# Conditioned rotary attention block with routed low-rank experts and feed-forward

A Trainium2 kernel in raw Bass, and a series of changes to it. Each change is traced through the code, then its result is given.

The kernel runs 1024 rows as G = 4 groups of N = 256 columns through conditioning, Q, K and V projections, rotary embedding, masked softmax attention, a router with low-rank experts and a Gelu feed-forward. The wq, wk, wv and wo weights are loaded into `raw` buffers; ScalarE copies each into an F32R high part, VectorE (Pool for wo) subtracts to get the low part, and `mm3` sums three products. PSUM is divided into rings A, S and F of 2, 2 and 4 banks, and every result has a number in a ring that `wait_free`, `wait_full` and `wait_read` turn into counts on the bank's semaphores. Each engine has its own queue in the block, and only semaphores order the queues. Several buffers are reused: `raw["wq"]` is a view of `pbd[:, 0]`, and the last tile's probabilities are written into `kbd`.

## The inputs

The reference program's inputs, by name, type and shape:

~~~text
x: float32 [32, 32, 512]
itok_B_0_30: int32 [32]
itok_B_0_7: int32 [32]
L0_cond_weights: float32 [32, 32, 32]
L0_attn_wq: float32 [512, 512]
L0_attn_wk: float32 [512, 512]
L0_attn_wv: float32 [512, 512]
L0_attn_wo: float32 [512, 512]
L0_cond2_W: float32 [512, 512]
L0_cond2_Wr: float32 [8, 512]
L0_cond2_A: float32 [8, 16, 512]
L0_cond2_B: float32 [8, 512, 16]
L0_ffn_up: float32 [16, 32, 128]
L0_ffn_down: float32 [16, 128, 32]
L0_ffn_perm: int32 [512]
~~~

## The kernel

This version passes the check below. Parts that the changes do not touch are left out, as marked.

~~~python
from contextlib import ExitStack
import numpy as np
import concourse.bass as bass
from concourse import mybir
F32 = mybir.dt.float32
F32R = mybir.dt.float32r
I32 = mybir.dt.int32
U32 = mybir.dt.uint32
BF16 = mybir.dt.bfloat16
ALU = mybir.AluOpType
ACT = mybir.ActivationFunctionType
AX_X = mybir.AxisListType.X
P = 128
B, T, D = 32, 32, 512
NH, HD = 32, 16
E, R = 8, 16
FH, FD, FM = 16, 32, 128
LANG_BIAS, SCALING = 5.0, 2.0
KC = D // P
TILES = B * T // P
BT = P // T
GT = 2
G = TILES // GT
N = GT * P
HC = P // HD
HG = HC // 2
XS = 2
MASKED = -1.0e30
_AT = {}
_W = 0
# ... lines 31 to 34 left out
CW = _W
# ... lines 36 to 38 left out
    def put(name, v):
        c[:, _AT[name][0]:_AT[name][1]] = v
# ... lines 41 to 55 left out
def build(nc, x, xT, who, wcond, wq, wk, wv, wo, w2b, wr, wa, up, down, perm, consts, cols, rows, out):
    ctx = ExitStack()
    with ctx:
        def sb(name, shape, dt=F32):
            return ctx.enter_context(nc.sbuf_tensor(name, shape, dt))
        def sem(name):
            return ctx.enter_context(nc.semaphore(name))
        WT = {n: sb(f"{n}T", [P, 2, KC, D], F32R) for n in ("wq", "wk", "wv", "wo", "w2")}
# ... lines 64 to 92 left out
        def rows_of(tile):
            return tile.rearrange("p (c k) -> p c k", c=KC)
        act0, act1 = (act[:, r, :, :, :].rearrange("p a b n -> p (a b n)") for r in range(2))
        pbd0 = pbd[:, 0, :, :, :].rearrange("p b c d -> p (b c d)")
        raw = {"wq": rows_of(pbd0), "wk": rows_of(act0), "wv": rows_of(act1), "wo": rows_of(act0)}
        rot_odd = x2[:, 2:4, :]
        kbd1 = kbd[:, 1, :, :, :].rearrange("p c b k -> p (c b k)")
        WB = D + P
# ... lines 101 to 103 left out
        seq_rows = kr[0:B, :, :].rearrange("p c n -> p (c n)")
        attn = xc
        col_no = xs[:, 0, 0, :]
        unperm, y2 = WT["wq"][:, 0, :, :], xc
        def rot_of(g, i):
            return rot_odd if g == 0 and i % 2 else rot[:, :, :]
        def ropes_to(g, i):
            return 4 * g + i if g else min(i + 1, 3)
        kbd_pbd = [kbd[:, i, :, :, :].rearrange("p c b k -> p (c b k)").rearrange("p (h b t) -> p h b t", b=BT, t=T)
                   for i in range(2)]
        def pbd_of(g, t, i):
            return kbd_pbd[i] if (g, t) == (G - 1, 1) else pbd[:, i, :, :, :]
        def pT(i):
            return pr[:, (i - 1) % 5, :, :]
# ... lines 118 to 124 left out
        def cut(*shape):
            n = int(np.prod(shape))
            v = small[:, _s[0]:_s[0] + n]
            _s[0] += n
            return v if len(shape) == 1 else v.rearrange("p (a b) -> p a b", a=shape[0])
# ... lines 130 to 137 left out
        def con(name):
            return cst[:, _AT[name][0]:_AT[name][1]]
        ident = con("ident")
        BANKS = {"A": 2, "S": 2, "F": 4}
        rings = {r: [ctx.enter_context(nc.psum_tensor(f"ps_{r}{i}", [P, 512], F32)) for i in range(n)]
# ... lines 143 to 145 left out
        def A(g, k):
            return "A", 8 * g + k
        def S_at(g):
            return 8 * g - 2 if g else 0
        def S_scores(g, i):
            if g == G - 1:
                return ("A", 8 * G + i) if i < 2 else ("S", S_at(g) + i - 2)
            return "S", S_at(g) + i
        def PVi(g, t):
            if g == G - 1:
                return "A", 8 * G + 2 + t
            return "S", S_at(g) + 4 + (2 if g else 1) * t
        def S_down(g, h):
            if g + 1 < G - 1:
                return "S", S_at(g + 1) + 5 + 2 * h
            return "S", S_at(G - 1) + 2 * (g - (G - 2)) + 2 + h
        F_AT = {}
        def f_fill(*names):
            for name in names:
                F_AT[name] = len(F_AT)
        f_fill(("w2", 0), ("w2", 1), ("w2", 2), ("b", 0), ("w2", 3))
        def f_ffn(g):
            f_fill((g, "LR"), (g, "LH"), (g, "W", 0), (g, "LT"))
            if g + 1 < G:
                f_fill((g, "W", 1))
            f_fill((g, "GTR"))
            f_fill(*((g, "UP", r, j) for r in range(2) for j in range(4)))
        for _g in range(G):
            if _g:
                f_ffn(_g - 1)
            f_fill((_g, "WO", 0), (_g, "WO", 1))
        f_ffn(G - 1)
        f_fill((G - 1, "UN", 0), (G - 1, "UN", 1))
        def Fi(*name):
            return "F", F_AT[name]
        def Wi(g, i):
            return ("A", 8 * G + 4) if (g, i) == (G - 1, 1) else Fi(g, "W", i)
        def Y_chunk(c):
            return ("A", 8 * G + 5) if c == KC - 1 else S_down(G - 1, c // 2)
        def vz_of(g, t):
            return vz[:, (GT * g + t) % 3, :, :]
        def prep(name, k=0):
            return Fi(name, k)
        def wait_rope(eng, g, i):
            if (g, i) == (0, 3):
                eng.wait_ge(roped_v, 1)
            else:
                eng.wait_ge(roped, ropes_to(g, i))
        def wait_kbd(eng, g, t, c):
            s = (kbd_v, kbd_p)[c % 2] if g else (kbd_p, kbd_v)[c // 2]
            eng.wait_ge(s, 4 * g + 2 * t + (c // 2 if g else c % 2) + 1)
        COND, Q, K_, V = 0, 2, 4, 6
        def bank(item):
            r, n = item
            return rings[r][n % BANKS[r]]
        def half_of(part, r):
            return xc[:, part, :, :].rearrange("p c (t r n) -> p c t r n", t=GT, r=2)[:, :, :, r, :]
        def by_half(item):
            return bank(item)[:, :].rearrange("p (c t n) -> p c t n", c=KC, t=GT)
        def wait_free(eng, item):
            r, n = item
            if n >= BANKS[r]:
                eng.wait_ge(free[r][n % BANKS[r]], n // BANKS[r])
        def wait_full(eng, item):
            r, n = item
            eng.wait_ge(full[r][n % BANKS[r]], n // BANKS[r] + 1)
        def wait_read(eng, item):
            r, n = item
            eng.wait_ge(free[r][n % BANKS[r]], n // BANKS[r] + 1)
        W_AT = {"wq": 0, "wk": 2, "wv": 4, "wo": 6, "a": 8}
        def wait_w(eng, name, n=2):
            if name == "wo":
                eng.wait_ge(wo_lo, n)
            else:
                eng.wait_ge(w_lo, W_AT[name] + n - (2 if name == "a" else 0))
        def wait_scored(eng, n):
            tile, c = n // KC, n % KC
            if c == KC - 1:
                wait_full(eng, S_scores(tile // GT, 2 * (tile % GT) + 1))
            else:
                eng.wait_ge(scored, (KC - 1) * tile + c + 1)
        def wait_pv(eng, n):
            tile, c = n // 4, n % 4
            if c == 3:
                wait_full(eng, PVi(tile // GT, tile % GT))
            else:
                eng.wait_ge(pv_done, 3 * tile + c + 1)
        def s_full(item):
            return full[item[0]][item[1] % BANKS[item[0]]]
        def s_free(item):
            return free[item[0]][item[1] % BANKS[item[0]]]
        d_x = [sem(f"d_x{g}") for g in range(G)]
        d_cst, d_ids, d_permc = sem("d_cst"), sem("d_ids"), sem("d_permc")
        d_w = {n: sem(f"d_{n}") for n in ("wq", "wk", "wv", "wo", "w2b", "a", "r")}
        d_seq, d_rows = sem("d_seq"), sem("d_rows")
        d_wq2 = sem("d_wq2")
        d_xt = [sem(f"d_xt{g}") for g in range(G)]
        d_x1 = [sem(f"d_x1_{g}") for g in range(G)]
        d_up, d_dn, d_wgs, d_wg = sem("d_up"), sem("d_dn"), sem("d_wgs"), [sem(f"d_wg{t}") for t in range(GT)]
        w_hi, w_lo, wo_lo = sem("w_hi"), sem("w_lo"), sem("wo_lo")
        d_out = [sem(f"d_out{g}") for g in range(G)]
# ... lines 247 to 261 left out
        pbd_zero, pbd_a, pv_done = sem("pbd_zero"), sem("pbd_a"), sem("pv_done")
        pbd_v, pbd_p, kbd_zero = sem("pbd_v"), sem("pbd_p"), sem("kbd_zero")
        o_hi = sem("o_hi")
        x1_hi, x1_low = sem("x1_hi"), sem("x1_low")
        gstep, gex_ready = sem("gstep"), sem("gex_ready")
        gap, gexp = sem("gap"), sem("gexp")
        hg_hi, hg_ready = sem("hg_hi"), sem("hg_ready")
        x_d = x.rearrange("(g t b) c d -> g (b c) t d", g=G, t=GT)
        out_d = out.rearrange("(g c p) n -> g p c n", g=G, p=P)
        w_d = {"wq": wq, "wk": wk, "wv": wv, "wo": wo}
        block = ctx.enter_context(nc.Block())
        @block.sync
        def _(sp):
            def load_x(g):
                sp.dma_start(xs[:, g % XS, :, :], x_d[g]).then_inc(d_x[g], 16)
            def load_xt(g):
                sp.dma_start(xt[:, g % 2, :, :], xT[g]).then_inc(d_xt[g], 16)
            def load_w(name):
                sp.dma_start(raw[name], w_d[name].rearrange("(c p) k -> p c k", p=P)).then_inc(d_w[name], 16)
            sp.dma_start(cst[:, :], consts).then_inc(d_cst, 16)
            wq_rows = wq.rearrange("(c p) k -> p c k", p=P)
            load_x(0)
            sp.dma_start(raw["wq"][:, 0:2, :], wq_rows[:, 0:2, :]).then_inc(d_w["wq"], 16)
            sp.wait_ge(d_wg[0], 16)
            sp.dma_start(raw["wq"][:, 2:4, :], wq_rows[:, 2:4, :]).then_inc(d_wq2, 16)
            sp.wait_ge(d_wg[1], 16)
            load_w("wk")
            load_w("wv")
            sp.wait_ge(d_seq, 16)
            sp.dma_start(rows, seq_rows).then_inc(d_rows, 16)
            load_x(1)
            sp.wait_ge(d_rows, 16)
            sp.dma_start(wg[:, GT:TILES, :],
                         rows.rearrange("(t b) (c d) -> (b c) t d", b=BT, c=T)[:, GT:TILES, :]).then_inc(d_wgs, 16)
            wait_w(sp, "wk")
            load_w("wo")
            sp.dma_start(raw_a, wa.rearrange("(c p) k -> p c k", p=P)).then_inc(d_w["a"], 16)
            sp.dma_start(upw[:, :, :], up).then_inc(d_up, 16)
            sp.dma_start(dn[:, :, :], down).then_inc(d_dn, 16)
            sp.dma_start(rT[:, :, :], wr.rearrange("(c p) k -> p c k", p=P)).then_inc(d_w["r"], 16)
            for r in range(2):
                wait_full(sp, A(0, COND + r))
            load_x(2)
            load_xt(0)
            wait_full(sp, prep("w2", KC - 1))
            load_xt(1)
            for r in range(2):
                wait_full(sp, A(1, COND + r))
            load_x(3)
            for r in range(2):
                wait_full(sp, A(2, COND + r))
            sp.dma_start(col_no, cols).then_inc(d_cols, 16)
            for g in range(G - 1):
                for i in range(2):
                    wait_read(sp, Fi(g, "WO", i))
                sp.dma_start(out_d[g], xt[:, g % 2, :, :]).then_inc(d_x1[g], 16)
                if g + 2 < G:
                    sp.wait_ge(d_x1[g], 16)
                    sp.wait_ge(x1_low, 2 * g + 2)
                    wait_full(sp, Fi(g, "LR"))
                    load_xt(g + 2)
            for i in range(2):
                at = slice(2 * i, 2 * i + 2)
                wait_read(sp, Fi(G - 1, "UN", i))
                sp.dma_start(out_d[G - 1][:, at, :], xt[:, (G - 1) % 2, at, :]).then_inc(d_out[G - 1], 16)
            for g in range(G):
                sp.wait_ge(d_out[g], 16 * KC if g < G - 1 else 16 * 2)
        @block.gpsimd
        def _(pool):
            pool.memset(vz[:, :, :, :], 0.0).then_inc(vz_zero, 1)
            def cond_rows(t):
                pool.indirect_dma_start(out=wg[:, t, :], out_offset=None,
                                        in_=wcond.rearrange("s c d -> (s c) d"),
                                        in_offset=bass.IndirectOffsetOnAxis(ap=idx[:, t:t + 1], axis=0)
                                        ).then_inc(d_wg[t], 16)
            def cond_seqs():
                pool.indirect_dma_start(out=seq_rows, out_offset=None,
                                        in_=wcond.rearrange("s c d -> s (c d)"),
                                        in_offset=bass.IndirectOffsetOnAxis(
                                            ap=ids[0:B, 2, 0:1].bitcast(U32), axis=0)
                                        ).then_inc(d_seq, 16)
            def perm_rows():
                for c in range(KC):
                    pool.indirect_dma_start(out=raw_w2b[c], out_offset=None, in_=w2b,
                                            in_offset=bass.IndirectOffsetOnAxis(
                                                ap=permc[:, c:c + 1].bitcast(U32), axis=0)
                                            ).then_inc(d_w["w2b"], 16)
            def rope(g, i):
                dst = (qr, kr)[i // 2][:, 2 * (i % 2):2 * (i % 2) + 2, :].rearrange("p c (b d) -> p (c b) d", d=T)
                rv = rot_of(g, i).rearrange("p c (b d) -> p (c b) d", d=T)
                pool.wait_ge(rot_shuf, ropes_to(g, i))
                pool.tensor_tensor(rv, rv, con("sin").unsqueeze(1).to_broadcast([P, 2 * N // T, T]),
                                   ALU.mult).then_inc(rot_sin, 1)
                pool.wait_ge(rot_sin, ropes_to(g, i))
                wait_read(pool, A(g, (Q, K_)[i // 2] + i % 2))
                pool.tensor_tensor(dst, dst, rv, ALU.add).then_inc(roped, 1)
            def k_blocks(g, t, c):
                n = 8 * g + 4 * t + c
# ... lines 360 to 370 left out
            def kbd_zeros(t):
                wait_full(pool, S_scores(G - 1, 2 * t + 1))
                pool.memset(kbd[:, t, :, :, :], 0.0).then_inc(kbd_zero, 1)
            def wo_los():
                for h in range(2):
                    rows = slice(2 * h, 2 * h + 2)
                    pool.wait_ge(w_hi, W_AT["wo"] + h + 1)
                    pool.tensor_tensor(WT["wo"][:, 1, rows, :], raw["wo"][:, rows, :],
                                       WT["wo"][:, 0, rows, :].bitcast(F32), ALU.subtract).then_inc(wo_lo, 1)
            def add_rows(g, *cs):
                if cs[0] == 0:
                    pool.wait_ge(rows_ready, G - 1)
                    pool.wait_ge(d_x1[g], 16)
                for c in cs:
                    wait_read(pool, S_down(g, c // 2))
                    pool.indirect_dma_start(out=out, out_offset=bass.IndirectOffsetOnAxis(
                                                ap=row_at[:, g, c:c + 1], axis=0),
                                            in_=y[:, c, :], in_offset=None, compute_op=ALU.add
                                            ).then_inc(d_out[g], 16)
            def probs_half(i):
                pool.wait_ge(normed, 4 * G)
                pool.wait_ge(d_out[G - 3], 16 * KC)
                if i:
                    pool.wait_ge(pbd_p, 2 * i)
                pool.wait_ge(turned, 4 * (G - 1) + i + 3)
                pool.wait_ge(kbd_zero, i + 1)
                for b in range(2, BT):
                    at = slice(T * b, T * b + T)
                    pool.tensor_copy(pbd_of(G - 1, 1, i)[at, :, b, :], pT(2 + i)[at, :, :]).then_inc(pbd_p, 1)
            def norm(g, i):
                n = 4 * g + i
                pool.wait_ge(recip, n + 1)
                pool.tensor_tensor(pr[:, i, :, :], pr[:, i, :, :],
                                   mx[:, i, :].unsqueeze(2).to_broadcast([P, NH // 2, T]),
                                   ALU.mult).then_inc(normed, 1)
# ... lines 406 to 411 left out
            pool.wait_ge(d_permc, 16)
            pool.wait_ge(d_w["wk"], 16)
            perm_rows()
            for i in range(3):
                rope(0, i)
            for t in range(GT):
                for c in range(2):
                    k_blocks(0, t, c)
            wait_w(pool, "wq")
            pool.memset(pbd[:, 0, :, :, :], 0.0).then_inc(pbd_zero, 1)
            for g in range(G):
# ... lines 423 to 438 left out
                else:
                    probs_half(0)
                    probs_half(1)
                    pool.wait_ge(pbd_p, 4)
                    add_rows(g - 1, 0, 1, 2, 3)
                if g + 2 == G:
# ... lines 445 to 450 left out
                    kbd_zeros(1)
                elif g and more:
                    add_rows(g - 1, 0, 1, 2, 3)
        @block.tensor
        def _(pe):
            def mm3(dst, hi_l, lo_l, hi_r, lo_r, start, stop, skip=False):
                pe.matmul(dst, hi_l, hi_r, start=start, stop=False, skip_group_check=skip)
                pe.matmul(dst, hi_l, lo_r, start=False, stop=False, skip_group_check=skip)
                return pe.matmul(dst, lo_l, hi_r, start=False, stop=stop, skip_group_check=skip)
            def prep_w2(k):
                it = prep("w2", k)
# ... lines 462 to 471 left out
            def cond(g, t):
# ... lines 473 to 478 left out
                for c in range(KC):
                    for r, it in enumerate(its):
                        rows = slice(P // 2 * r, P // 2 * r + P // 2)
                        at = P * c + P // 2 * t
                        last = pe.matmul(bank(it)[:, at:at + P // 2], xs[rows, g % XS, t, P * c:P * c + P],
                                         wbd[rows, t, :, :], start=True, stop=True, skip_group_check=True)
                        if t == GT - 1 and c == KC - 1:
                            last.then_inc(s_full(it), 1)
            def qk(g, name, first, i):
                W = WT[name]
                if name == "wq" and i == 0:
                    for r in range(2):
                        wait_read(pe, A(g, COND + r))
                it = A(g, first + i)
                wait_free(pe, it)
                for k in range(KC):
                    if g == 0 and i == 0 and k % 2 == 0:
                        wait_w(pe, name, k // 2 + 1)
                    for h in range(2):
                        c = 2 * i + h
                        last = mm3(bank(it)[:, N * h:N * h + N],
                                   W[:, 0, k, P * c:P * c + P], W[:, 1, k, P * c:P * c + P],
                                   xc[:, 0, k, :], xc[:, 1, k, :], h == 0 and k == 0, h == 1 and k == KC - 1,
                                   skip=True)
                last.then_inc(s_full(it), 1)
            def v(g, t):
                it = A(g, V + t)
                wait_free(pe, it)
                W = WT["wv"]
                for k in range(KC):
                    last = mm3(bank(it)[:, :], xc[:, 0, k, P * t:P * t + P], xc[:, 1, k, P * t:P * t + P],
                               W[:, 0, k, :], W[:, 1, k, :], k == 0, k == KC - 1)
                last.then_inc(s_full(it), 1)
            def scores(g, t):
                its = [S_scores(g, 2 * t + r) for r in range(2)]
                if g == 0 and t == 0:
                    pe.wait_ge(mask_ready, 3)
                for it in its:
                    wait_free(pe, it)
                for r, it in enumerate(its):
                    rows = slice(P // 2 * r, P // 2 * r + T)
                    pe.matmul(bank(it)[:, :], ident_b[rows, :, :],
                              mask_b[rows, :].unsqueeze(1).to_broadcast([T, NH // 2, T]),
                              start=True, stop=False, skip_group_check=True)
                wait_rope(pe, g, 3)
                for c in range(KC):
                    wait_kbd(pe, g, t, c)
                    for b in range(BT):
                        at = P * t + T * b
                        for r in range(2):
                            rows = slice(P // 2 * r, P // 2 * r + P // 2)
                            last = pe.matmul(bank(its[r])[T * b:T * b + T, P * c:P * c + P],
                                             qr[rows, c, at:at + T], kbd[rows, t, c, b, :], start=False, stop=True,
                                             skip_group_check=True)
                            if c == KC - 1 and b == BT - 1:
                                last.then_inc(s_full(its[r]), 1)
                    if c < KC - 1:
                        last.then_inc(scored, 1)
            def pv(g, t, c):
                it = PVi(g, t)
                if c == 0:
                    wait_free(pe, it)
                    wait_read(pe, A(g, V + t))
                n = 8 * g + 4 * t + c
                if (g, t) == (G - 1, 1):
                    pe.wait_ge(pbd_v, c // 2 + 1)
                    pe.wait_ge(pbd_p, 2 * (c // 2) + 2)
                else:
                    pe.wait_ge(pbd_a, n // 2 + 1)
                for e in range(2):
                    for j in range(4):
                        last = pe.matmul(bank(it)[32 * j:32 * j + 32, P * c:P * c + P],
                                         vz_of(g, t)[:, 4 * c + j, HD * e:HD * e + 2 * HD],
                                         pbd_of(g, t, c // 2)[:, HC * (c % 2) + 2 * j + e, :, :],
                                         start=(e == 0), stop=(e == 1), skip_group_check=True)
                last.then_inc(pv_done if c < KC - 1 else s_full(it), 1)
            def wo_proj(g, i):
                it = Fi(g, "WO", i)
                wait_free(pe, it)
                for t in range(GT):
                    wait_read(pe, PVi(g, t))
                W, o = WT["wo"], attn
                for h in range(2):
                    c = 2 * i + h
# ... lines 563 to 567 left out
            def router(g):
                it = Fi(g, "LR")
                wait_free(pe, it)
                for i in range(2):
                    wait_read(pe, Fi(g, "WO", i))
                for k in range(KC):
                    last = pe.matmul(bank(it)[T * k:T * k + T, 0:N], rT[:, k, :], xt[:, g % 2, k, :],
                                     start=True, stop=True, skip_group_check=True)
                last.then_inc(s_full(it), 1)
            def lora_down(g, i):
                it = Fi(g, "LH")
                if i == 0:
                    wait_free(pe, it)
# ... lines 581 to 586 left out
            def turn_logits(g):
                it = Fi(g, "LT")
                wait_free(pe, it)
                wait_read(pe, Fi(g, "LR"))
                for t in range(GT):
                    last = pe.matmul(bank(it)[:, E * t:E * t + E], lg[:, P * t:P * t + P], con("pick"),
                                     start=True, stop=True)
                last.then_inc(s_full(it), 1)
            def turn_gates(g):
                it = Fi(g, "GTR")
                wait_free(pe, it)
                pe.wait_ge(gex_ready, g + 1)
# ... lines 599 to 602 left out
            def experts_base(g, c, ks=range(KC)):
                it = Wi(g, c // 2)
                if c % 2 == 0 and ks[0] == 0:
                    wait_free(pe, it)
                W, h = WT["w2"], c % 2
                for k in ks:
                    mm3(bank(it)[:, N * h:N * h + N], W[:, 0, k, P * c:P * c + P], W[:, 1, k, P * c:P * c + P],
                        x1[:, 0, k, :], x1[:, 1, k, :], h == 0 and k == 0, False, skip=True)
            def experts_lora(g, i):
                it = Wi(g, i)
# ... lines 613 to 661 left out
            qk(0, "wk", K_, 1)
            pe.wait_ge(d_w["w2b"], 16 * KC)
            for k in range(KC - 1):
                prep_w2(k)
# ... lines 666 to 674 left out
            for g in range(G):
# ... lines 676 to 753 left out
                if g == 0:
                    wait_read(pe, prep("w2", KC - 1))
                    wait_read(pe, prep("b"))
                    wait_w(pe, "a", 1)
                    pe.wait_ge(d_w["r"], 16)
                    pe.wait_ge(d_up, 16)
                    pe.wait_ge(d_dn, 16)
# ... lines 761 to 782 left out
            for i in range(2):
                unpermute(0, 0, i, first=True)
                unpermute(1, 0, i)
            wait_read(pe, S_down(G - 1, 0))
            for i in range(2):
                unpermute(0, 1, i)
                unpermute(1, 1, i)
            for i in range(2):
                pe.wait_ge(y_hi, 2)
                unpermute(2, 0, i)
                pe.wait_ge(y_hi, 3)
                unpermute(3, 0, i)
                pe.wait_ge(y_low, 1)
                unpermute(2, 1, i)
                pe.wait_ge(y_low, 2)
                unpermute(3, 1, i, last=True)
        @block.scalar
        def _(sc):
            def copy(dst, src):
                return sc.activation(dst, src, ACT.Copy)
            def w_his(name, src, dst, landed, halves=(0, 1)):
                for h, got in enumerate(landed):
                    if h not in halves:
                        continue
                    if got is not None:
                        sc.wait_ge(got, 16)
                    rows = slice(KC // len(landed) * h, KC // len(landed) * h + KC // len(landed))
                    copy(dst[:, 0, rows, :], src[:, rows, :]).then_inc(w_hi, 1)
            def blocks(g):
                sc.wait_ge(d_wgs, 16)
                for r in range(2):
                    wait_full(sc, A(g - 1, COND + r))
                for b in range(2):
                    i = sc.activation(wbd[:, :, b, :], wg[:, GT * g:GT * g + GT, :], ACT.Copy,
                                      scale=con("pair")[:, b:b + 1])
                i.then_inc(wbd_ready, 1)
            def turned_hi(it, dst):
                wait_full(sc, it)
                copy(dst, bank(it)[:, :]).then_inc(prep_hi, 1)
            def cond_hi(g, r):
                it = A(g, COND + r)
                wait_full(sc, it)
                sc.activation(half_of(0, r), by_half(it), ACT.Copy).then_inc(xc_hi, 1)
            def v_out(g, t):
                it = A(g, V + t)
                if g == 0 and t == 0:
                    sc.wait_ge(vz_zero, 1)
                if GT * g + t >= 3:
                    wait_full(sc, PVi(*divmod(GT * g + t - 3, GT)))
                wait_full(sc, it)
                dst = vz_of(g, t).rearrange("p q (s f) -> p q s f", f=HD)[:, :, 0:3:2, :]
                copy(dst, bank(it)[:, :].rearrange("p (q s f) -> p q s f", s=2, f=HD)).then_inc(s_free(it), 1)
            def exp(g, i):
                wait_read(sc, S_scores(g, i))
                sc.activation(pr[:, i, :, :], pr[:, i, :, :], ACT.Exp, scale=float(HD) ** -0.5
                              ).then_inc(exped, 1)
            def gate_exp(g):
                sc.wait_ge(gap, g + 1)
                sc.activation(odds, odds, ACT.Exp).then_inc(gexp, 1)
            def gelu_table(g):
                sc.activation(unused[:, g:g + 1], con("pos"), ACT.Gelu)
            def h_out(g):
                it = Fi(g, "LH")
                wait_full(sc, it)
                copy(hs, bank(it)[:, 0:N]).then_inc(s_free(it), 1)
            def probs_block(g, t, i):
# ... lines 849 to 857 left out
                last.then_inc(pbd_a, 1)
            def split_hi(it, dst, s):
                wait_full(sc, it)
                copy(dst, bank(it)[:, :].rearrange("p (c n) -> p c n", n=dst.shape[-1])).then_inc(s, 1)
            def gelu(g, r):
                for j in range(4):
                    it = Fi(g, "UP", r, j)
                    wait_full(sc, it)
                    if g and j == 0:
                        wait_full(sc, S_down(g - 1, r))
                    sc.activation(act[:, r, j, :, :], bank(it)[:, :].rearrange("p (h n) -> p h n", h=2), ACT.Gelu
                                  ).then_inc(s_free(it), 1)
            def x2_out(g, i):
                it = Wi(g, i)
                wait_full(sc, it)
                copy(x2[:, 2 * i:2 * i + 2, :], bank(it)[:, :].rearrange("p (c n) -> p c n", n=N)
                     ).then_inc(s_free(it), 1)
            def y_out(g, i):
                it = S_down(g, i)
                wait_full(sc, it)
                if g:
# ... lines 879 to 881 left out
            def y_his(i):
                wait_full(sc, Fi(G - 1, "WO", 1))
                split_hi(S_down(G - 1, i), y2[:, 0, 2 * i:2 * i + 2, :], y_hi)
            def y_hi_chunk(c):
                it = Y_chunk(c)
                wait_full(sc, it)
                copy(y2[:, 0, c, :], bank(it)[:, 0:N]).then_inc(y_hi, 1)
            def o_out(g, t):
                if g + 1 < G:
                    wait_full(sc, A(g + 1, V + t))
                split_hi(PVi(g, t), attn[:, 0, :, P * t:P * t + P], o_hi)
            def x1_out(g, i):
                wait_read(sc, Fi(g, "WO", i))
                copy(x1[:, 0, 2 * i:2 * i + 2, :], xt[:, g % 2, 2 * i:2 * i + 2, :]).then_inc(x1_hi, 1)
            sc.dma_start(ids[:, :, :], who).then_inc(d_ids, 16)
            sc.dma_start(permc[:, :], perm).then_inc(d_permc, 16)
            w_his("wq", raw["wq"], WT["wq"], (d_w["wq"], d_wq2), (0,))
            cond_hi(0, 0)
            cond_hi(0, 1)
            w_his("wq", raw["wq"], WT["wq"], (d_w["wq"], d_wq2), (1,))
            w_his("wk", raw["wk"], WT["wk"], (d_w["wk"], None))
            w_his("wv", raw["wv"], WT["wv"], (d_w["wv"], None))
            blocks(1)
            for k in range(KC - 1):
                turned_hi(prep("w2", k), WT["w2"][:, 0, k, :])
            turned_hi(prep("b"), bT[:, 0, :])
            w_his("wo", raw["wo"], WT["wo"], (d_w["wo"], None))
            v_out(0, 0)
            turned_hi(prep("w2", KC - 1), WT["w2"][:, 0, KC - 1, :])
            exp(0, 0)
            v_out(0, 1)
            exp(0, 1)
            cond_hi(1, 0)
            cond_hi(1, 1)
            w_his("a", raw_a, aT, (d_w["a"],))
            for g in range(G):
                more = g + 1 < G
# ... lines 919 to 985 left out
        def _(ve):
            steps = [0]
            def step(ins):
                steps[0] += 1
                ins.then_inc(setup, 1)
                ve.wait_ge(setup, steps[0])
            def split_lo(it, hi, lo, s_hi, n_hi):
                ve.wait_ge(s_hi, n_hi)
                src = bank(it)[:, 0:hi.free_size()]
                if len(hi.shape) == 3:
                    src = src.rearrange("p (c n) -> p c n", n=hi.shape[-1])
                wait_full(ve, it)
                ve.tensor_tensor(lo, src, hi.bitcast(F32), ALU.subtract).then_inc(s_free(it), 1)
            def w_los(name, src, dst, n, halves=(0, 1)):
                for h in halves[:n]:
                    rows = slice(KC // n * h, KC // n * h + KC // n)
                    ve.wait_ge(w_hi, W_AT[name] + h + 1)
                    ve.tensor_tensor(dst[:, 1, rows, :], src[:, rows, :], dst[:, 0, rows, :].bitcast(F32),
                                     ALU.subtract).then_inc(w_lo, 1)
            def w2_los(*ks):
                for k in ks:
                    split_lo(prep("w2", k), WT["w2"][:, 0, k, :], WT["w2"][:, 1, k, :], prep_hi,
                             k + 1 if k < KC - 1 else KC + 1)
            def cond_lo(g, r):
                it = A(g, COND + r)
                ve.wait_ge(xc_hi, GT * g + r + 1)
                wait_full(ve, it)
                ve.tensor_tensor(half_of(1, r), by_half(it), half_of(0, r).bitcast(F32), ALU.subtract
                                 ).then_inc(s_free(it), 1)
            def first_blocks(t):
                ve.wait_ge(d_wg[t], 16)
                for b in range(2):
                    i = ve.tensor_scalar(wbd[:, t, b, :], wg[:, t, :], con("pair")[:, b:b + 1], None, ALU.mult)
                i.then_inc(wbd_ready, 1)
            def blocks(g):
                ve.wait_ge(d_wgs, 16)
                for r in range(2):
                    wait_full(ve, A(g - 1, COND + r))
                for b in range(2):
                    i = ve.tensor_scalar(wbd[:, :, b, :], wg[:, GT * g:GT * g + GT, :],
                                         con("pair")[:, b:b + 1], None, ALU.mult)
                i.then_inc(wbd_ready, 1)
            def rope(g, i):
                n = 4 * g + i
                it = A(g, (Q, K_)[i // 2] + i % 2)
                dst = (qr, kr)[i // 2][:, 2 * (i % 2):2 * (i % 2) + 2, :].rearrange("p c (b d) -> p (c b) d", d=T)
                src = bank(it)[:, :]
                wait_full(ve, it)
                if n > 1:
                    ve.wait_ge(roped, n - 1)
                if (g, i) == (0, 2):
                    ve.wait_ge(d_rows, 16)
                half = HD // 2
                order = [(j + half) if j % HD < half else (j - half) for j in range(32)]
                ve.stream_shuffle(rot_of(g, i).rearrange("p c n -> p (c n)"), src, order
                                  ).then_inc(rot_v if (g, i) == (0, 3) else rot_shuf, 1)
                ve.tensor_tensor(dst, src.rearrange("p (c d) -> p c d", d=T),
                                 con("cos").unsqueeze(1).to_broadcast([P, 2 * N // T, T]), ALU.mult
                                 ).then_inc(s_free(it), 1)
                if (g, i) == (0, 3):
                    rv = rot_of(g, i).rearrange("p c (b d) -> p (c b) d", d=T)
                    ve.wait_ge(rot_v, 1)
                    ve.tensor_tensor(rv, rv, con("sin").unsqueeze(1).to_broadcast([P, 2 * N // T, T]),
                                     ALU.mult).then_inc(rot_v, 1)
                    ve.wait_ge(rot_v, 2)
                    wait_read(ve, it)
                    ve.tensor_tensor(dst, dst, rv, ALU.add).then_inc(roped_v, 1)
            def k_blocks(g, t, c):
                n = 8 * g + 4 * t + c
                wait_rope(ve, g, 2 + c // 2)
                if g == 0 and t == 1:
                    wait_full(ve, prep("w2", KC - 1))
                if g:
# ... lines 1059 to 1065 left out
            def max_shift(g, i):
                it = S_scores(g, i)
                n = 4 * g + i
                src = bank(it)[:, :].rearrange("p (h s) -> p h s", s=T)
                wait_full(ve, it)
                ve.tensor_reduce(mx[:, i, :], src, AX_X, ALU.max).then_inc(maxed, 1)
                ve.wait_ge(maxed, n + 1)
                ve.tensor_tensor(pr[:, i, :, :], src, mx[:, i, :].unsqueeze(2).to_broadcast([P, NH // 2, T]),
                                 ALU.subtract).then_inc(s_free(it), 1)
            def sums(g, i):
# ... lines 1076 to 1080 left out
            def turn(g, i):
                ve.wait_ge(normed, 4 * g + i + 1)
                if i:
                    ve.wait_ge(turned, 4 * g + i)
                ve.transpose(pT(i), pr[:, i, :, :]).then_inc(turned, 1)
# ... lines 1086 to 1092 left out
            def o_lo(g, t):
                at = slice(P * t, P * t + P)
                o = attn
                split_lo(PVi(g, t), o[:, 0, :, at], o[:, 1, :, at], o_hi, GT * g + t + 1)
# ... lines 1097 to 1102 left out
                                 ).then_inc(s_free(it), 1)
            def x1_lo(g, i):
                at = slice(2 * i, 2 * i + 2)
                ve.wait_ge(x1_hi, 2 * g + i + 1)
                ve.tensor_tensor(x1[:, 1, at, :], xt[:, g % 2, at, :], x1[:, 0, at, :].bitcast(F32), ALU.subtract
                                 ).then_inc(x1_low, 1)
            def unpermuter():
                wait_full(ve, A(G - 1, Q + 1))
                ve.wait_ge(d_cols, 16)
                for c in range(KC):
                    ve.tensor_scalar(unperm[:, c, :], col_no, permf[:, c:c + 1], None, ALU.is_equal
                                     ).then_inc(unperm_ready, 1)
            def y_lo_half():
                split_lo(S_down(G - 1, 0), y2[:, 0, 0:2, :], y2[:, 1, 0:2, :], y_hi, 1)
            def y_lo_chunk(c):
                it = Y_chunk(c)
                ve.wait_ge(y_hi, c)
                wait_full(ve, it)
                ve.tensor_tensor(y2[:, 1, c, :], bank(it)[:, 0:N],
                                 y2[:, 0, c, :].bitcast(F32), ALU.subtract).then_inc(y_low, 1)
            def x2_second():
                it = Wi(G - 1, 1)
                wait_full(ve, it)
                ve.tensor_copy(x2[:, 2:4, :], bank(it)[:, :].rearrange("p (c n) -> p c n", n=N)
                               ).then_inc(s_free(it), 1)
            def add_ffn(i):
                it = Fi(G - 1, "UN", i)
                half = xt[:, (G - 1) % 2, 2 * i:2 * i + 2, :]
                wait_full(ve, it)
                ve.tensor_tensor(half, bank(it)[:, :].rearrange("p (c n) -> p c n", n=N), half, ALU.add
                                 ).then_inc(s_free(it), 1)
            def logits_out(g):
                it = Fi(g, "LR")
                wait_full(ve, it)
                ve.tensor_copy(lg, bank(it)[:, 0:N]).then_inc(s_free(it), 1)
            gsteps = [0]
            def gate(ins):
                gsteps[0] += 1
                ins.then_inc(gstep, 1)
                ve.wait_ge(gstep, gsteps[0])
            def gates_top(g):
                it = Fi(g, "LT")
                wide = [P, GT, E]
                def w(v):
                    return v.unsqueeze(2).to_broadcast(wide)
# ... lines 1148 to 1168 left out
            def gate_h(g):
                it = Fi(g, "GTR")
                wait_full(ve, it)
                wait_read(ve, Fi(g, "LH"))
                ve.tensor_tensor(hgf, bank(it)[:, 0:N], hs, ALU.mult).then_inc(s_free(it), 1)
                wait_read(ve, it)
# ... lines 1175 to 1182 left out
                                  langf.unsqueeze(2).to_broadcast([P, TILES, E]), ALU.is_equal))
            step(ve.tensor_scalar(bias, bias, LANG_BIAS, None, ALU.mult))
            ve.tensor_copy(mask_b[:, :], con("causal")).then_inc(mask_ready, 1)
            for r in range(2):
                rows = slice(P // 2 * r, P // 2 * r + T)
                ve.tensor_copy(ident_b[rows, :, :], con("ident")[rows, rows].unsqueeze(1).to_broadcast([T, BT, T])
                               ).then_inc(mask_ready, 1)
            ve.wait_ge(d_permc, 16)
            step(ve.tensor_copy(permf, permc[:, :]))
            for g in range(G - 1):
                ve.tensor_scalar(row_at[:, g, :], permc[:, :], 1.0, float(D * g), ALU.mult, ALU.add
                                 ).then_inc(rows_ready, 1)
            w_los("wq", raw["wq"], WT["wq"], 2, (0,))
            first_blocks(0)
            first_blocks(1)
            cond_lo(0, 0)
            cond_lo(0, 1)
            w_los("wq", raw["wq"], WT["wq"], 2, (1,))
            w_los("wk", raw["wk"], WT["wk"], 2)
            rope(0, 0)
            rope(0, 1)
            w_los("wv", raw["wv"], WT["wv"], 2, (0,))
            rope(0, 2)
            w_los("wv", raw["wv"], WT["wv"], 2, (1,))
            rope(0, 3)
            k_blocks(0, 0, 2)
            k_blocks(0, 0, 3)
            w2_los(0)
            max_shift(0, 0)
            max_shift(0, 1)
            k_blocks(0, 1, 2)
            k_blocks(0, 1, 3)
            sums(0, 0)
# ... lines 1216 to 1221 left out
            for g in range(G):
                more = g + 1 < G
                if g and not more:
                    logits_out(g - 1)
                    turn(g, 1)
# ... lines 1227 to 1317 left out
_INS = ["x", "xT", "ids", "L0_cond_weights", "L0_attn_wq", "L0_attn_wk", "L0_attn_wv", "L0_attn_wo", "w2b",
# ... lines 1319 to 1338 left out
def kernel(**inputs):
# ... lines 1340 to 1344 left out
    def give(name, a):
        a = np.ascontiguousarray(a)
        arrays[name] = a
        args.append(nc.dram_tensor(name, a.shape, mybir.dt.from_np(a.dtype), kind="ExternalInput").ap())
# ... lines 1349 to 1353 left out
    args.append(nc.dram_tensor("rows", (B, T * T), F32, kind="Internal").ap())
    args.append(nc.dram_tensor("out_0", (G * D, N), F32, kind="ExternalOutput").ap())
# ... lines 1356 to 1359 left out
~~~

## The check

Each version is built for the chip and then run in the instruction-level simulator with its race detector on. The run must end, and the outputs must be finite and agree with the reference within bounds. A version can fail by a data race (a PSUM bank conflict among them), a semaphore race, a deadlock, NaN or inf, wrong values, a read of memory that it has not written, or a refusal by the build. The simulator fills memory that was never written with NaN and refuses most reads of bytes that still belong to an earlier tile.

## Change 1, to the kernel above

~~~diff
--- before.py
+++ after.py
@@ -491,15 +491,14 @@
                         wait_read(pe, A(g, COND + r))
                 it = A(g, first + i)
                 wait_free(pe, it)
-                for k in range(KC):
-                    if g == 0 and i == 0 and k % 2 == 0:
-                        wait_w(pe, name, k // 2 + 1)
-                    for h in range(2):
-                        c = 2 * i + h
+                for h in range(2):
+                    c = 2 * i + h
+                    for k in range(KC):
+                        if g == 0 and c == 0 and k % 2 == 0:
+                            wait_w(pe, name, k // 2 + 1)
                         last = mm3(bank(it)[:, N * h:N * h + N],
                                    W[:, 0, k, P * c:P * c + P], W[:, 1, k, P * c:P * c + P],
-                                   xc[:, 0, k, :], xc[:, 1, k, :], h == 0 and k == 0, h == 1 and k == KC - 1,
-                                   skip=True)
+                                   xc[:, 0, k, :], xc[:, 1, k, :], k == 0, k == KC - 1)
                 last.then_inc(s_full(it), 1)
             def v(g, t):
                 it = A(g, V + t)
~~~

In `qk` the loops over `h` and `k` are exchanged, so each half of the bank is accumulated over all `k` in turn with its own start and stop, and group checking is on. Two things are to be checked: whether `wait_w` still precedes the first read of every `k` slice of `W`, and whether the start at `h == 1` finds the `h == 0` columns needing no further accumulation.

`w_los` with n = 2 raises `w_lo` once for rows 0:2 and once for rows 2:4, each after `w_hi` for the same rows. `wait_w(pe, name, 1)` therefore covers k = 0 and 1, and `wait_w(pe, name, 2)` covers k = 2 and 3, high and low parts alike. The guard holds at k = 0 and k = 2 of `c == 0`, which is the first trip of the `i == 0` call, ahead of that k's `mm3`. The `h == 1` trip follows on the same queue. Both subtracts of wq and wk precede `rope(0, 0)` on VectorE, so no wait on a Q or K bank holds them back.

Columns 0:256 take 3 x 4 = 12 matmuls at `h == 0`; columns 256:512 take 12 at `h == 1`. The Trainium skill, "PSUM — Partial Sum Buffer", states that a starting matmul clears the bits of the whole bank over its quadrants, not the data. When the second start comes, the left columns hold their full sum and receive nothing more. The right columns overwrite once and then add 11 times. The first group stops at k = 3 before the second opens, so the group check is met.

Verdict: it passes the check.

Result: the version passed the check.

## Change 2, on top of change 1

This one passes the check and is taken as given; a later change starts from it.

~~~diff
--- before.py
+++ after.py
@@ -280,11 +280,11 @@
                 sp.dma_start(raw[name], w_d[name].rearrange("(c p) k -> p c k", p=P)).then_inc(d_w[name], 16)
             sp.dma_start(cst[:, :], consts).then_inc(d_cst, 16)
             wq_rows = wq.rearrange("(c p) k -> p c k", p=P)
+            sp.dma_start(raw["wq"][:, 0:2, :], wq_rows[:, 0:2, :]).then_inc(d_w["wq"], 16)
             load_x(0)
-            sp.dma_start(raw["wq"][:, 0:2, :], wq_rows[:, 0:2, :]).then_inc(d_w["wq"], 16)
-            sp.wait_ge(d_wg[0], 16)
             sp.dma_start(raw["wq"][:, 2:4, :], wq_rows[:, 2:4, :]).then_inc(d_wq2, 16)
-            sp.wait_ge(d_wg[1], 16)
+            for t in range(GT):
+                sp.wait_ge(d_wg[t], 16)
             load_w("wk")
             load_w("wv")
             sp.wait_ge(d_seq, 16)
@@ -799,10 +799,8 @@
         def _(sc):
             def copy(dst, src):
                 return sc.activation(dst, src, ACT.Copy)
-            def w_his(name, src, dst, landed, halves=(0, 1)):
+            def w_his(name, src, dst, landed):
                 for h, got in enumerate(landed):
-                    if h not in halves:
-                        continue
                     if got is not None:
                         sc.wait_ge(got, 16)
                     rows = slice(KC // len(landed) * h, KC // len(landed) * h + KC // len(landed))
@@ -894,10 +892,9 @@
                 copy(x1[:, 0, 2 * i:2 * i + 2, :], xt[:, g % 2, 2 * i:2 * i + 2, :]).then_inc(x1_hi, 1)
             sc.dma_start(ids[:, :, :], who).then_inc(d_ids, 16)
             sc.dma_start(permc[:, :], perm).then_inc(d_permc, 16)
-            w_his("wq", raw["wq"], WT["wq"], (d_w["wq"], d_wq2), (0,))
+            w_his("wq", raw["wq"], WT["wq"], (d_w["wq"], d_wq2))
             cond_hi(0, 0)
             cond_hi(0, 1)
-            w_his("wq", raw["wq"], WT["wq"], (d_w["wq"], d_wq2), (1,))
             w_his("wk", raw["wk"], WT["wk"], (d_w["wk"], None))
             w_his("wv", raw["wv"], WT["wv"], (d_w["wv"], None))
             blocks(1)
@@ -1194,9 +1191,9 @@
             w_los("wq", raw["wq"], WT["wq"], 2, (0,))
             first_blocks(0)
             first_blocks(1)
+            w_los("wq", raw["wq"], WT["wq"], 2, (1,))
             cond_lo(0, 0)
             cond_lo(0, 1)
-            w_los("wq", raw["wq"], WT["wq"], 2, (1,))
             w_los("wk", raw["wk"], WT["wk"], 2)
             rope(0, 0)
             rope(0, 1)
~~~

## Change 3, on top of change 1

~~~diff
--- before.py
+++ after.py
@@ -541,7 +541,7 @@
                 n = 8 * g + 4 * t + c
                 if (g, t) == (G - 1, 1):
                     pe.wait_ge(pbd_v, c // 2 + 1)
-                    pe.wait_ge(pbd_p, 2 * (c // 2) + 2)
+                    pe.wait_ge(pbd_p, c // 2 + 1)
                 else:
                     pe.wait_ge(pbd_a, n // 2 + 1)
                 for e in range(2):
~~~

For the last tile, `pv` now waits for `pbd_p` to reach `c // 2 + 1` in place of `2 * (c // 2) + 2`. Two things are to be checked: whether the `pbd_v` count covers the blocks of `pbd_of(G - 1, 1, c // 2)` that `probs_half` does not write, and whether the `pbd_p` count awaited covers every copy that `probs_half(c // 2)` makes.

`probs_half` copies blocks b in `range(2, BT)`, so b = 2 and b = 3, and leaves b = 0 and 1 to the writer counted by `pbd_v`. The line `pe.wait_ge(pbd_v, c // 2 + 1)` is not touched by the diff: one count for each half, as in the version it starts from.

Each of the two copies ends in `.then_inc(pbd_p, 1)`, so `probs_half(0)` takes `pbd_p` to 2 and `probs_half(1)` takes it to 4. At c = 0 the tensor queue now goes on at 1. Block 2 sits on partitions 64:96 and block 3 on 96:128. The count of 1 is the increment of the copy of block 2, so it says nothing about the later copy of block 3. The first matmul reads `pbd_of(3, 1, 0)`, a view of `kbd[:, 0]`, over all 128 partitions, block 3 included. No other wait in `pv` names a Pool copy of the probabilities.

The read of `kbd` thus races the write of block 3. At c = 2 the count of 2 covers no copy of `probs_half(1)`, but c = 0 is issued first.

Verdict: it fails with a data race.

Result: the version failed with a data race.

~~~text
RaceCondition: Single-core race (core 0)
READ(kbd) without proper synchronization with prior op WRITE(kbd) which is Pool instruction #91, but this READ is only synchronized with Pool instructions through #90.
Prior Instruction I-341 :  PL TensorCopy out=[dt.float32@kbd_set+393312:[[4096, 32], [128, 16], [1, 32]]] in=[dt.float32@pr_set+246272:[[2560, 32], [1, 512]]]  update:S[pbd_p]++1
Current Instruction I-2174 :  PE Matmult wait:S[pbd_p]>=1 out=[dt.float32@ps_A1_set:[[512, 32], [1, 128]]] in=[dt.float32@kbd_set:[[4096, 128], [1, 128]], dt.float32@vz_set+768:[[2304, 128], [1, 32]]] start_tensor_calc=True stop_tensor_calc=False tile_size=(128, 32) tile_position=(0, 0) 
~~~

## Change 4, to the kernel above

~~~diff
--- before.py
+++ after.py
@@ -280,11 +280,11 @@
                 sp.dma_start(raw[name], w_d[name].rearrange("(c p) k -> p c k", p=P)).then_inc(d_w[name], 16)
             sp.dma_start(cst[:, :], consts).then_inc(d_cst, 16)
             wq_rows = wq.rearrange("(c p) k -> p c k", p=P)
+            sp.dma_start(raw["wq"][:, 0:2, :], wq_rows[:, 0:2, :]).then_inc(d_w["wq"], 16)
             load_x(0)
-            sp.dma_start(raw["wq"][:, 0:2, :], wq_rows[:, 0:2, :]).then_inc(d_w["wq"], 16)
-            sp.wait_ge(d_wg[0], 16)
             sp.dma_start(raw["wq"][:, 2:4, :], wq_rows[:, 2:4, :]).then_inc(d_wq2, 16)
-            sp.wait_ge(d_wg[1], 16)
+            for t in range(GT):
+                sp.wait_ge(d_wg[t], 16)
             load_w("wk")
             load_w("wv")
             sp.wait_ge(d_seq, 16)
~~~

On the sync queue the first half of wq is loaded before `load_x(0)`, the second half follows at once, and both `d_wg` waits come after it. Two things are to be checked: whether `raw["wq"]` rows 2:4 have no earlier user that the `d_wg[0]` wait ordered, and whether both `d_wg` waits still precede `load_w("wk")` and every later load that relies on them.

`raw["wq"]` is a view of `pbd[:, 0]`. The `d_wg[0]` wait stands for the gather into `wg[:, 0, :]`, which does not touch that view. Pool's `pool.memset(pbd[:, 0, :, :, :], 0.0)` waits for `w_lo` >= 2, which VectorE raises after its subtract of rows 2:4, itself behind ScalarE's copy at `w_hi` 2. That copy waits for `d_wq2`. Both halves of wq can now be in flight together. The Trainium skill, "DMA: Bandwidth & Descriptors", warns of two transfers in flight sharing one semaphore; here each half has its own, and `load_x(0)` has `d_x[0]`. Rows 2:4 have no earlier user.

The loop over `range(GT)` waits for `d_wg[0]` and then `d_wg[1]`, and `load_w("wk")`, `load_w("wv")` and `sp.wait_ge(d_seq, 16)` come after it. The later load into `wg[:, GT:TILES, :]` writes slices 2 to 7, while the gathers write slices 0 and 1. When the queue reaches either wait it has issued cst, both wq halves and x 0, at least what the kernel above had issued there. No awaited count is left further back, so the queue goes on.

Verdict: it passes the check.

Result: the version passed the check.

## Change 5, on top of change 2

~~~diff
--- before.py
+++ after.py
@@ -165,10 +165,7 @@
                 F_AT[name] = len(F_AT)
         f_fill(("w2", 0), ("w2", 1), ("w2", 2), ("b", 0), ("w2", 3))
         def f_ffn(g):
-            f_fill((g, "LR"), (g, "LH"), (g, "W", 0), (g, "LT"))
-            if g + 1 < G:
-                f_fill((g, "W", 1))
-            f_fill((g, "GTR"))
+            f_fill((g, "LR"), (g, "LH"), (g, "W", 0), (g, "LT"), (g, "W", 1), (g, "GTR"))
             f_fill(*((g, "UP", r, j) for r in range(2) for j in range(4)))
         for _g in range(G):
             if _g:
~~~

`f_ffn` now gives every group, the last included, an F ring number for `(g, "W", 1)`, placed before `(g, "GTR")`. Two things are to be checked: whether `Wi` and its users agree with `F_AT` on where `(G - 1, "W", 1)` lives, and whether every number in the F ring is filled and freed once, so that the counts in `wait_free` and `wait_full` for later items are reached.

`Wi` returns `("A", 8 * G + 4)` for `(G - 1, 1)`, and `experts_base`, `experts_lora` and `x2_second` all ask `Wi`. Group 3's second W item therefore stays at A number 36, and the new F number has neither filler nor reader. Counting `f_fill` from 0, group 3 gets LR 55, LH 56, `(3, "W", 0)` 57, LT 58, the unused number 59, GTR 60, the UP items 61 to 68, and UN 69 and 70.

The F ring has 4 banks, so 59 belongs to bank 3. That bank's earlier numbers are 3, 7, and so on to 55: 14 items and 14 frees. Numbers 60, 61 and 62 need 15 frees of banks 0, 1 and 2, and those have 15 earlier items each. `(3, "UP", 0, 2)` is 63, and `wait_free` asks 63 // 4 = 15 frees of bank 3, where 14 is the total.

The next free there belongs to `gelu(3, 0)` at `j == 2`. It waits in `wait_full` for 16 fills, and even the fill of 63 would be the 15th. The tensor queue waits for that free, and the free waits for the tensor queue. The final `wait_read(sp, Fi(G - 1, "UN", i))` is never met.

Verdict: it deadlocks.

Result: the version deadlocked.

~~~text
DeadlockException: Deadlock detected!
simulate(): machine quiescent with 41 timeline(s) still parked — deadlock:
  core 0 I-101: parked on SemWait { wait: SyncWait { sync_type: semaphore, id: 113, ant_name: Some("F1_free"), wait_mode: sem_ge_imm, wait_value: Some(18), wait_reg: None }, receive_overhead_ns: 0 }
  core 0 I-2385: parked on DeviceAcquire { device: Engine { engine: PE, component: WAIT_STAGE }, role: OTHER, parts: DeviceParts { mask: 65535, mode: 0 } }
  core 0 I-2385: parked on SemWait { wait: SyncWait { sync_type: semaphore, id: 115, ant_name: Some("F3_free"), wait_mode: sem_ge_imm, wait_value: Some(15), wait_reg: None }, receive_overhead_ns: 29 }
  core 0 I-2387: parked on DeviceAcquire { device: Engine { engine: PE, component: WAIT_STAGE }, role: OTHER, parts: DeviceParts { mask: 65535, mode: 0 } }
[cut]
~~~
